# A change to a kernel

A Trainium2 kernel in raw Bass. Each change is traced through the code before it is run; then its result is given, and at the end why.

## The kernel

This version passes the check below. Parts that the changes do not touch are left out, as marked.

~~~python
from contextlib import ExitStack
import concourse.bass as bass
from concourse import mybir
def gps_layer(nc, x, src, dst, gnn_W, gnn_a, w_ql, w_qr, w_key, w_value, gate_W, gate_b, expert_W, expert_b, out):
    f32, f32r = mybir.dt.float32, mybir.dt.float32r
    f16, i32, i16 = mybir.dt.float16, mybir.dt.int32, mybir.dt.int16
    ALU, ACT, AX = mybir.AluOpType, mybir.ActivationFunctionType, mybir.AxisListType
    P = 128
    N, D = x.shape
    E = src.shape[0]
    NE = expert_b.shape[0]
    NT = (N + P - 1) // P
    KB = D // P
    HALF = 512
    NH = D // HALF
    MB = HALF // P
    ROWS = [min(P, N - t * P) for t in range(NT)]
    EP = 125
    EC = E // EP
    assert EP * EC == E
    NB = 7
    CK = 4
    GE = CK * P
    NG = (E + NT * GE) // GE
    NG += NG % 2
    NC = NG * CK
    NW = (N + 3) // 4 * 4
    NEG_SLOPE, GNN_EPS, LN_EPS, GATE_EPS, W_THRES, TOPK = 0.1, 1e-5, 1e-5, 1e-4, 0.1, 2
    NBLK = (TOPK * N + NE * P) // P
    NSLOT = NBLK + 1
    AT_ONCE = 3
    F32_MAX = 3.4028234e38
    SCOLS = [(c, min(HALF, NW - c)) for c in range(0, NW, HALF)]
    base = (nc.sbuf_base + 31) // 32 * 32
    RING, BIG, ACC, RAW, QT, SMALL = 0, 16384, 36864, 47104, 49152, 52224
    ctx = ExitStack()
    with ctx:
        def at(name, word, shape, dt=f32):
            return nc.alloc_sbuf_tensor_at(name, shape, dt, offset=base + 4 * word)
        small_at = [SMALL]
        def small(name, shape, dt=f32):
            words = 1
            for s in shape[1:]:
                words *= s
            t = at(name, small_at[0], shape, dt)
            small_at[0] += (words + 7) // 8 * 8
            assert base + 4 * small_at[0] <= nc.sbuf_usable_end
            return t
        def sem(name):
            return ctx.enter_context(nc.semaphore(name))
# ... lines 51 to 56 left out
        UPPER = [sum(KB - i for i in range(m)) * P for m in range(KB)]
        NUP = UPPER[-1] + P
        LOWER = {}
# ... lines 60 to 62 left out
        NLOW = len(LOWER) * P
# ... lines 64 to 105 left out
        HS = 8
        hot_r = at("hot_r", QT, [P, HS, P], f16)
        hot_c = at("hot_c", QT + 512, [P, HS, 2, NC], f16)
        QE = QT + 512 + HS * NC
# ... lines 110 to 120 left out
        x_in = at("x_in", QT, [P, 2, D])
# ... lines 122 to 131 left out
        EX = BIG + 3 * KB * D
# ... lines 133 to 135 left out
        y = at("y", EX + 3 * D, [P, D])
        bias = at("bias", EX + 4 * D, [P, 2, D])
        assert EX + 6 * D <= RAW
        EARLY = (SMALL - RAW) // D
        x2 = [at(f"x2_{t}", RAW + t * D if t < EARLY else RING + (t - EARLY) * D, [P, D]) for t in range(NT)]
        y_lower = [at(f"y_lower{t}", RING + (NT - EARLY + t) * D, [P, D]) for t in range(NT)]
        y_higher = [at(f"y_higher{t}", BIG + t * D, [P, D]) for t in range(NT)]
        G = RAW
        def gate(name, shape, dt=f32):
            nonlocal G
            words = 1
            for d in shape[1:]:
                words *= d
            t = at(name, G, shape, dt)
            G += (words + 7) // 8 * 8
            assert G <= SMALL
            return t
        g_p = gate("g_p", [P, NT, NE])
        g_key = gate("g_key", [P, NT, NE])
# ... lines 155 to 163 left out
        g_t = gate("g_t", [P, NT])
# ... lines 165 to 174 left out
        tok = gate("tok", [P, NT])
        valid = gate("valid", [P, NT])
        tokv = gate("tokv", [P, NT])
        tri2 = gate("tri2", [P, P])
        io16 = gate("io16", [P, P], f16)
        tok_r = gate("tok_r", [P, 2 * NT, P], f16)
        tok_c = gate("tok_c", [P, 2 * NT, NSLOT], f16)
        ident = small("ident", [P, P])
        ones = small("ones", [P, P])
        stats = small("stats", [P, 2, 6])
        mvx = small("mvx", [P, 2, 2])
# ... lines 186 to 195 left out
        d_tab = small("d_tab", [P, NC], f16)
        g_first = small("g_first", [P, NT + 1], i32)
        gb = small("gb", [P, NE])
        w12 = small("w12", [P, 2, NT])
        pos12 = small("pos12", [P, 2, NT], i32)
        bounds = small("bounds", [P, NE + 1], i32)
        tok_of = small("tok_of", [P, NSLOT], i32)
        tok_now = small("tok_now", [P, 1], i32)
        hexp = small("hexp", [P, 1])
        rank = small("rank", [P, NE])
        ps = ctx.enter_context(nc.psum_tensor("ps", [P, 8, HALF], f32))
        kv_d = nc.dram_tensor("kv_d", (D, D), f32).ap()
        mix_d = nc.dram_tensor("mix_d", (N, D), f32).ap()
        x2_d = nc.dram_tensor("x2_d", (N, D), f32).ap()
        xn2_d = nc.dram_tensor("xn2_d", (N, D), f32).ap()
        y_d = nc.dram_tensor("y_d", ((NBLK + 1) * P, D), f32).ap()
        def half(w, h):
            return w.rearrange("(k p) n -> p k n", p=P)[:, :, h * HALF:(h + 1) * HALF]
        CH = [half(w_value, 0), half(w_key, 0), half(w_key, 1), half(w_value, 1), half(w_key, 0), half(w_key, 1),
              half(w_ql, 0), half(w_qr, 0), half(w_ql, 1), half(w_qr, 1), half(kv_d, 0), half(kv_d, 1),
              half(gnn_W, 0), half(gnn_W, 1)]
        C_KV, C_W, C_EXP = 10, 12, 14
        UNITS = 4
        owner, first = [], {}
        def phase(name, owners):
            first[name] = len(owner)
            owner.extend(owners)
        G_PIECES = []
# ... lines 224 to 230 left out
        LOW_KEYS = list(LOWER)
        LOW_BANKS = [LOW_KEYS[i:i + 4] for i in range(0, len(LOW_KEYS), 4)]
# ... lines 233 to 254 left out
        def released(n):
            return (s_free_act if owner[n] == "act" else s_free_dve), owner[:n + 1].count(owner[n])
        def qt_job(t, i):
            return first["QTMIX"] + (0 if t == 0 else 4 * t - 2) + i
        def mix_job(t, h):
            return first["QTMIX"] + (4 + 4 * t if t < NT - 1 else 4 * NT - 2) + h
# ... lines 261 to 279 left out
        s_x2s = [sem(f"s_x2s{i}") for i in range(2)]
        s_var, s_sd = sem("s_var"), sem("s_sd")
        s_xn2d = [sem(f"s_xn2d{i}") for i in range(2)]
        s_gate_used, s_gate, s_gexp = sem("s_gate_used"), sem("s_gate"), sem("s_gexp")
        s_tri2, s_gtot, s_gtotp, s_toks, s_tokp, s_route = (sem(n) for n in (
            "s_tri2", "s_gtot", "s_gtotp", "s_toks", "s_tokp", "s_route"))
        s_er = [sem(f"s_er{k}") for k in range(KB)]
        s_w12 = sem("s_w12")
        s_bias = [sem(f"s_bias{i}") for i in range(2)]
        s_ehi, s_elo = sem("s_ehi"), sem("s_elo")
        s_gx, s_tok, s_tok_in, s_tr, s_lhi, s_llo, s_mm, s_ye, s_ys, s_rest = (sem(n) for n in (
            "s_gx", "s_tok", "s_tok_in", "s_tr", "s_lhi", "s_llo", "s_mm", "s_ye", "s_ys", "s_rest"))
        s_x2r, s_fin, s_finw = sem("s_x2r"), sem("s_fin"), sem("s_finw")
        s_y12 = [[sem(f"s_y12_{c}_{t}") for t in range(NT)] for c in range(2)]
        s_out = sem("s_out")
        s_chain = sem("s_chain")
        s_pool = sem("s_pool")
        block = ctx.enter_context(nc.Block())
# ... lines 298 to 303 left out
        GNN_END = gnn_job[NT - 1] + 3
        def place_chunks(phase_no, m):
            i, total = phase_no * KB + m - MB, 2 * NH * KB - MB
            if i < 0:
                return range(0)
            return range(EC * i // total, EC * (i + 1) // total)
        @block.sync
        def _(sp):
            def load_unit(u):
                c, r = divmod(u, UNITS)
                if u >= 2:
                    sp.wait_ge(s_wlo, u - 1)
                sp.dma_start(w_raw[:, u % 2], CH[c][:, 2 * r:2 * r + 2, :]).then_inc(s_raw[u % 2], 16)
# ... lines 317 to 356 left out
            for t in range(NT + 1):
                if t < NT:
                    if t >= 2:
                        sp.wait_ge(s_x2s[t % 2], 16 * (t // 2))
                    sp.dma_start(mix_in[0:ROWS[t], t % 2, :], mix_d[t * P:t * P + ROWS[t], :]).then_inc(s_mx[t % 2], 16)
                    sp.dma_start(x_in[0:ROWS[t], t % 2, :], x[t * P:t * P + ROWS[t], :]).then_inc(s_mx[t % 2], 16)
                if t == 0:
                    sp.wait_ge(s_full, first["H1"] + NT)
                    sp.dma_start(gw[:, :, :], gate_W.rearrange("(k p) e -> p k e", p=P)).then_inc(s_gw, 16)
                    sp.dma_start(gb[:, :], gate_b.rearrange("(o e) -> o e", o=1).partition_broadcast(P)).then_inc(s_gw, 16)
                if t >= 1:
                    i = t - 1
                    sp.wait_ge(s_xn2, NT + i + 1)
                    sp.dma_start(xn2_d[i * P:i * P + ROWS[i], :], xn2[0:ROWS[i], i % 2, :]).then_inc(s_xn2d[i % 2], 16)
                    sp.dma_start(x2_d[i * P:i * P + ROWS[i], :], x_in[0:ROWS[i], i % 2, :]).then_inc(s_x2s[i % 2], 16)
            def load_expert(e, running=None):
                for k in range(KB):
                    if running is not None and k == AT_ONCE:
                        sp.wait_ge(s_gx, first_block[running] * 16 + 32)
                    if e >= 1:
                        sp.wait_ge(s_elo, KB * (e - 1) + k + 1)
                    sp.dma_start(e_raw[k][:, :], expert_W[e, k * P:(k + 1) * P, :]).then_inc(s_er[k], 16)
            def load_x2(tiles):
                for t in tiles:
                    sp.dma_start(x2[t][0:ROWS[t], :], x2_d[t * P:t * P + ROWS[t], :]).then_inc(s_x2r, 16)
            def load_bias(e):
                sp.dma_start(bias[:, e % 2, :], expert_b[e:e + 1, :].partition_broadcast(P)).then_inc(s_bias[e % 2], 16)
            sp.wait_ge(s_x2, NT)
            sp.wait_ge(s_full, GNN_END)
            load_expert(0)
            load_bias(0)
            load_bias(1)
            load_expert(1)
            sp.sem_inc(s_ys, 16)
            sp.wait_ge(s_route, 1)
            first_block = [sp.value_load(bounds[0:1, e:e + 1], min_val=0, max_val=NBLK) for e in range(NE + 1)]
            for e in range(NE):
                if e + 2 < NE:
                    load_expert(e + 2, running=e)
                if 1 <= e < NE - 1:
                    load_bias(e + 1)
                if e == NE - 1:
                    sp.wait_ge(s_rest, (NBLK + 1) * 16)
                with sp.Fori(first_block[e], first_block[e + 1]) as i:
                    sp.wait_ge(s_ye, i * 2 + 4)
                    sp.dma_start(y_d[bass.ds(i * P, P), :], y[:, :]).then_inc(s_ys, 16)
                    if e < NE - 1:
                        sp.sem_inc(s_rest, 16)
                if e == 2:
                    for i in range(2):
                        sp.wait_ge(s_xn2d[i], 16 * (NT // 2))
                    with sp.Fori(first_block[NE - 1], NBLK + 1) as i:
                        sp.dma_start(y_d[bass.ds(i * P, P), :], xn2_d[0:P, :]).then_inc(s_rest, 16)
                if e == NE - 3:
                    sp.wait_ge(s_w12, 1)
                    for i in range(2):
                        sp.wait_ge(s_x2s[i], 16 * (NT // 2))
                    load_x2(range(EARLY))
                if e == NE - 2:
                    load_x2(range(EARLY, NT))
            for t in range(NT):
                sp.wait_ge(s_finw, t + 1)
                sp.dma_start(out[t * P:t * P + ROWS[t], :], x2[t][0:ROWS[t], :]).then_inc(s_out, 16)
            sp.wait_ge(s_out, 16 * NT)
        @block.gpsimd
        def _(pool):
            nc.gpsimd.memset(ident[:, :], 0.0).then_inc(s_pool, 1)
            nc.gpsimd.memset(ones[:, :], 1.0).then_inc(s_const, 1)
            pool.wait_ge(s_pool, 1)
            nc.gpsimd.affine_select(out=ident[:, :], in_=ident[:, :], compare_op=ALU.not_equal, fill=1.0,
                                    base=0, pattern=[[-1, P]], channel_multiplier=1).then_inc(s_const, 1)
            nc.gpsimd.iota(rank[:, :], [[-1, NE]], base=NE, channel_multiplier=0,
                           allow_small_or_imprecise_dtypes=True).then_inc(s_const, 1)
            nc.gpsimd.memset(tri[:, :], 0.0).then_inc(s_pool, 1)
            pool.wait_ge(s_pool, 2)
            nc.gpsimd.affine_select(out=tri[:, :], in_=tri[:, :], compare_op=ALU.is_ge, fill=1.0,
# ... lines 433 to 484 left out
            for k in range(KB):
                pool.wait_ge(s_ehi, k + 1)
                nc.gpsimd.tensor_tensor(e_lo[0][:, k, :], e_raw[k][:, :], e_hi[0][:, k, :].bitcast(f32),
                                        ALU.subtract).then_inc(s_elo, 1)
            pool.wait_ge(s_route, 1)
            for i in range(2):
                pool.wait_ge(s_xn2d[i], 16 * (NT // 2))
            n_blocks = pool.value_load(bounds[0:1, NE:NE + 1], min_val=NE, max_val=NBLK)
            def gather(i):
                nc.gpsimd.tensor_copy(tok_now[:, :], tok_of[:, bass.ds(i, 1)]).then_inc(s_tok, 1)
                pool.wait_ge(s_tok, i + 1)
                pool.sem_inc(s_tok_in, 1)
                nc.gpsimd.indirect_dma_start(out=gx[:, :], out_offset=None, in_=xn2_d,
                                             in_offset=bass.IndirectOffsetOnAxis(ap=tok_now[:, :], axis=0)).then_inc(s_gx, 16)
            def gather_y(c, rows):
                for t in range(NT):
                    nc.gpsimd.indirect_dma_start(out=rows[t][0:ROWS[t], :], out_offset=None, in_=y_d,
                                                 in_offset=bass.IndirectOffsetOnAxis(ap=pos12[0:ROWS[t], c, t:t + 1], axis=0)
                                                 ).then_inc(s_y12[c][t], 16)
            gather(0)
            with pool.Fori(1, n_blocks + 1) as i:
                pool.wait_ge(s_tr, i * 2)
                gather(i)
            last_expert = pool.value_load(bounds[0:1, NE - 1:NE], min_val=NE - 1, max_val=NBLK - 1)
            pool.wait_ge(s_ys, last_expert * 16 + 16)
            pool.sem_inc(s_tok_in, 1)
            pool.wait_ge(s_mm, last_expert * 3)
            pool.sem_inc(s_tok_in, 1)
            pool.wait_ge(s_rest, (NBLK + 1) * 16)
            gather_y(0, y_lower)
            pool.wait_ge(s_ys, n_blocks * 16 + 16)
            pool.wait_ge(s_mm, n_blocks * 3)
            pool.sem_inc(s_tok_in, 1)
            gather_y(1, y_higher)
        @block.scalar
        def _(act):
            def split_hi(u):
                c, r = divmod(u, UNITS)
                act.wait_ge(s_raw[u % 2], 16 * (u // 2 + 1))
                if u == UNITS:
                    act.wait_ge(s_pos, 1)
                if c >= 2 and r == 0 and c in ring_free:
                    act.wait_ge(s_full, ring_free[c])
                nc.scalar.copy(w_hi[c % 2][:, 2 * r:2 * r + 2, :], w_raw[:, u % 2]).then_inc(s_whi, 1)
            def evac(n, dst_ap, rows=P, cols=HALF):
                act.wait_ge(s_full, n + 1)
                i = nc.scalar.copy(dst_ap, ps[0:rows, n % NB, 0:cols])
                if owner[n] == "act":
                    i.then_inc(s_free_act, 1)
                else:
                    i.then_inc(s_hi, 1)
# ... lines 536 to 654 left out
            def expert_hi(e):
                for k in range(KB):
                    act.wait_ge(s_er[k], 16 * (e + 1))
                    nc.scalar.copy(e_hi[e % 2][:, k, :], e_raw[k][:, :]).then_inc(s_ehi, 1)
            def block_hi(i, g):
                act.wait_ge(s_tr, i * 2 + (g + 1))
                nc.scalar.copy(lt_hi[:, MB * g:MB * g + MB, :],
                               ps[:, 4 + g, :].rearrange("p (b c) -> p b c", c=P)).then_inc(s_lhi, 1)
# ... lines 663 to 681 left out
        def _(dve):
            chained = [0]
            def link(i):
                chained[0] += 1
                i.then_inc(s_chain, 1)
                dve.wait_ge(s_chain, chained[0])
            def split_lo(u):
                c, r = divmod(u, UNITS)
                dve.wait_ge(s_whi, u + 1)
                nc.vector.tensor_tensor(w_lo[c % 2][:, 2 * r:2 * r + 2, :], w_raw[:, u % 2],
                                        w_hi[c % 2][:, 2 * r:2 * r + 2, :].bitcast(f32), ALU.subtract).then_inc(s_wlo, 1)
            hi_count = [0]
            def evac_lo(n, dst_ap, src_ap, hi_ap):
                hi_count[0] += 1
                dve.wait_ge(s_hi, hi_count[0])
                nc.vector.tensor_tensor(dst_ap, src_ap, hi_ap.bitcast(f32), ALU.subtract).then_inc(s_free_dve, 1)
            def norm_stats(t):
                w, v = ROWS[t], mvx[0:ROWS[t], t % 2, :]
                dve.wait_ge(s_x[t], 16)
                for g in range(2):
                    i = nc.vector.bn_stats(stats[0:w, g, :], acc[0:w, t, g * HALF:(g + 1) * HALF])
                link(i)
                link(nc.vector.bn_aggr(v, stats[0:w, :, :].rearrange("p a b -> p (a b)")))
                nc.vector.tensor_copy(mean[0:w, t:t + 1], v[:, 0:1])
                nc.vector.tensor_scalar(v[:, 1:2], v[:, 1:2], LN_EPS, None, ALU.add).then_inc(s_var, 1)
                dve.wait_ge(s_var, t + 1)
            def normalise(t):
                w = ROWS[t]
                dve.wait_ge(s_sd, t + 1)
                link(nc.vector.reciprocal(nt2[0:w, :], sdx[0:w, t % 2:t % 2 + 1]))
                link(nc.vector.scalar_tensor_tensor(nt1[0:w, :], nt2[0:w, :], nt2[0:w, :], mvx[0:w, t % 2, 1:2], ALU.mult, ALU.mult))
                link(nc.vector.tensor_scalar(nt1[0:w, :], nt1[0:w, :], -0.5, 1.5, ALU.mult, ALU.add))
                link(nc.vector.tensor_tensor(rstd[0:w, t:t + 1], nt1[0:w, :], nt2[0:w, :], ALU.mult))
                nc.vector.tensor_scalar(acc[0:w, t, :], acc[0:w, t, :], mean[0:w, t:t + 1], rstd[0:w, t:t + 1],
                                        ALU.subtract, ALU.mult).then_inc(s_xn, 1)
# ... lines 717 to 728 left out
            V = nc.vector
            def gram_lo(i):
                m, lo, w = G_PIECES[i]
                off, n = UPPER[m] + lo - m * P, first["G"] + i
                evac_lo(n, gu_lo[:, off:off + w], ps[:, n % NB, 0:w], gu_hi[:, off:off + w])
# ... lines 734 to 779 left out
            def place_hot(j):
                if j >= HS:
                    dve.wait_ge(s_ph_used, j - HS + 1)
                s = j % HS
                V.tensor_scalar(hot_r[e_, s, :], iota16[e_, 0:P], pos_lo[e_, j:j + 1], None, ALU.is_equal)
                for i, v in enumerate((src1, dlo)):
                    last = V.tensor_scalar(hot_c[e_, s, i, :], iota16[e_, :], pos_hi[e_, j:j + 1], v[e_, j:j + 1],
                                           ALU.is_equal, ALU.mult)
                last.then_inc(s_ph, 1)
# ... lines 789 to 840 left out
            def mix_out(t):
                w = ROWS[t]
                for h in range(NH):
                    n = mix_job(t, h)
                    dve.wait_ge(s_full, n + 1)
                    nc.vector.tensor_copy(acc[0:w, t, h * HALF:(h + 1) * HALF], ps[0:w, n % NB, :]).then_inc(s_free_dve, 1)
# ... lines 847 to 875 left out
            def scores(t):
                z = att[:, t % 2]
                if t == 0:
                    dve.wait_ge(s_free_act, released(first["AL"] + len(SCOLS) - 1)[1])
                if t >= 2:
                    dve.wait_ge(s_atthi, t - 1)
                    dve.wait_ge(s_attlo, t - 1)
                    dve.wait_ge(s_sum, t - 1)
                link(nc.vector.tensor_tensor(z, al_bc[:, t * P:(t + 1) * P].unsqueeze(1).to_broadcast([P, NT, P]),
                                             ar[:, :].unsqueeze(2).to_broadcast([P, NT, P]), ALU.add))
                nc.vector.scalar_tensor_tensor(z, z, NEG_SLOPE, z, ALU.mult, ALU.max).then_inc(s_z, 1)
# ... lines 887 to 902 left out
            def weights(t):
                w, z = ROWS[t], att[:, t % 2]
                dve.wait_ge(s_e, t + 1)
                nc.vector.scalar_tensor_tensor(z[:, :, 0:w], z[:, :, 0:w], F32_MAX, cnt[:, :, t * P:t * P + w],
                                               ALU.min, ALU.mult).then_inc(s_att, 1)
# ... lines 908 to 954 left out
            def over_experts(v):
                return v.unsqueeze(2).to_broadcast([P, NT, NE])
            def over_tiles(v):
                return v.unsqueeze(1).to_broadcast([P, NT, NE])
# ... lines 959 to 963 left out
            S = sc[:, :, :]
# ... lines 965 to 968 left out
            def choose(pick, scores):
                link(V.tensor_tensor(g_key[:, :, :], scores, over_experts(g_m[:, :]), ALU.is_ge))
                link(V.tensor_tensor(g_key[:, :, :], g_key[:, :, :], over_tiles(rank[:, :]), ALU.mult))
                link(V.tensor_reduce(g_t[:, :], g_key[:, :, :], AX.X, ALU.max))
                link(V.tensor_tensor(pick, g_key[:, :, :], over_experts(g_t[:, :]), ALU.is_equal))
# ... lines 974 to 976 left out
            choose(g_two[:, :, :], g_s2[:, :, :])
            V.tensor_scalar(valid[:, :], tok[:, :], float(N), None, ALU.is_lt)
            link(V.tensor_tensor(g_mask[:, :, :], g_one[:, :, :], g_two[:, :, :], ALU.add))
            V.tensor_tensor(tokv[:, :], tok[:, :], valid[:, :], ALU.mult)
            link(V.tensor_tensor(g_in[:, :, :], g_mask[:, :, :].rearrange("p t e -> p e t"),
                                 valid[:, :].unsqueeze(1).to_broadcast([P, NE, NT]), ALU.mult))
            flat2 = g_in[:, :, :].rearrange("p a b -> p (a b)")
            link(V.tensor_tensor_scan(g_run[:, :, :].rearrange("p a b -> p (a b)"), flat2, flat2, 0.0, ALU.add, ALU.max))
            link(V.memset(g_ends[:, :], 0.0))
            link(V.tensor_copy(g_ends[:, 1:NE + 1], g_run[:, :, NT - 1]))
            V.tensor_tensor(g_tot[:, :], g_ends[:, 1:NE + 1], g_ends[:, 0:NE], ALU.subtract).then_inc(s_gtot, 1)
            dve.wait_ge(s_gtotp, 1)
            link(V.tensor_scalar(g_nbi[:, :], ps[:, 7, NE:2 * NE], float(P - 1), None, ALU.add))
# ... lines 990 to 1011 left out
            for c in range(2):
                C2 = slice(c * NT, (c + 1) * NT)
                V.tensor_tensor(tok_r[:, C2, :], io16[:, :].unsqueeze(1).to_broadcast([P, NT, P]),
                                p_lo[:, c, :].unsqueeze(2).to_broadcast([P, NT, P]), ALU.is_equal)
                link(V.tensor_tensor(tok_c[:, C2, :], io16[:, 0:NSLOT].unsqueeze(1).to_broadcast([P, NT, NSLOT]),
                                     p_hi[:, c, :].unsqueeze(2).to_broadcast([P, NT, NSLOT]), ALU.is_equal))
                V.tensor_tensor(tok_c[:, C2, :], tok_c[:, C2, :], tokv[:, :].unsqueeze(2).to_broadcast([P, NT, NSLOT]),
                                ALU.mult).then_inc(s_toks, 1)
            dve.wait_ge(s_tokp, 1)
            V.tensor_copy(tok_of[:, :], ps[:, 7, 0:NSLOT]).then_inc(s_route, 1)
            dve.sem_inc(s_ye, 2)
            def expert_lo(e):
                for k in range(KB):
                    dve.wait_ge(s_ehi, KB * e + k + 1)
                    V.tensor_tensor(e_lo[e % 2][:, k, :], e_raw[k][:, :], e_hi[e % 2][:, k, :].bitcast(f32),
                                    ALU.subtract).then_inc(s_elo, 1)
            def block_lo(i, g):
                dve.wait_ge(s_lhi, i * 2 + (g + 1))
                V.tensor_tensor(lt_lo[:, MB * g:MB * g + MB, :], ps[:, 4 + g, :].rearrange("p (b c) -> p b c", c=P),
                                lt_hi[:, MB * g:MB * g + MB, :].bitcast(f32), ALU.subtract).then_inc(s_llo, 1)
            for g in range(2):
                block_lo(0, g)
            dve.wait_ge(s_gexp, 1)
            link(V.tensor_reduce(g_t[:, :], g_p[:, :, :], AX.X, ALU.add))
            link(V.reciprocal(g_t[:, :], g_t[:, :]))
            link(V.tensor_tensor(g_p[:, :, :], g_p[:, :, :], over_experts(g_t[:, :]), ALU.mult))
            link(V.tensor_scalar(g_p[:, :, :], g_p[:, :, :], W_THRES, None, ALU.max))
            for c, pick in enumerate((g_one, g_two)):
                link(V.tensor_tensor(g_key[:, :, :], g_p[:, :, :], pick[:, :, :], ALU.mult))
                link(V.tensor_reduce(w12[:, c, :], g_key[:, :, :], AX.X, ALU.add))
            link(V.tensor_tensor(g_t[:, :], w12[:, 0, :], w12[:, 1, :], ALU.add))
            link(V.reciprocal(g_t[:, :], g_t[:, :]))
            link(V.tensor_scalar(g_t[:, :], g_t[:, :], 1.0 / TOPK, None, ALU.mult))
            V.tensor_tensor(w12[:, :, :], w12[:, :, :], g_t[:, :].unsqueeze(1).to_broadcast([P, 2, NT]), ALU.mult).then_inc(s_w12, 1)
            first_block = [dve.value_load(bounds[0:1, e:e + 1], min_val=0, max_val=NBLK) for e in range(NE + 1)]
            for e in range(NE):
                if e + 1 < NE:
                    expert_lo(e + 1)
                dve.wait_ge(s_bias[e % 2], 16 * (e // 2 + 1))
                with dve.Fori(first_block[e], first_block[e + 1]) as i:
                    block_lo(i + 1, 0)
                    dve.wait_ge(s_ys, i * 16 + 16)
                    for h in range(NH):
                        c = slice(h * HALF, (h + 1) * HALF)
                        dve.wait_ge(s_mm, i * 3 + (2 + h))
                        V.tensor_tensor(y[:, c], ps[:, h, :], bias[:, e % 2, c], ALU.add).then_inc(s_ye, 1)
                    block_lo(i + 1, 1)
            dve.wait_ge(s_x2r, 16 * NT)
            for t in range(NT):
                v = x2[t][0:ROWS[t], :]
                dve.wait_ge(s_y12[0][t], 16)
                V.scalar_tensor_tensor(v, y_lower[t][0:ROWS[t], :], w12[0:ROWS[t], 0, t:t + 1], v, ALU.mult, ALU.add).then_inc(s_fin, 1)
            for t in range(NT):
                v = x2[t][0:ROWS[t], :]
                dve.wait_ge(s_fin, t + 1)
                dve.wait_ge(s_y12[1][t], 16)
                V.scalar_tensor_tensor(v, y_higher[t][0:ROWS[t], :], w12[0:ROWS[t], 1, t:t + 1], v, ALU.mult, ALU.add).then_inc(s_finw, 1)
        @block.tensor
        def _(pe):
            def bank_free(n):
                if n >= NB:
                    pe.wait_ge(*released(n - NB))
            def chunk_ready(c):
                pe.wait_ge(s_wlo, UNITS * (c + 1))
            def three(o, lh, ll, rh, rl, k, last_k):
                nc.tensor.matmul(o, lh, rh, start=(k == 0), stop=False)
                nc.tensor.matmul(o, lh, rl, start=False, stop=False)
                return nc.tensor.matmul(o, ll, rh, start=False, stop=(k == last_k))
            def gram_piece(i, t):
                m, lo, w = G_PIECES[i]
                r = ROWS[t]
                a, b = (v[0:r, t, m * P:(m + 1) * P] for v in (xn_hi, xn_lo))
                c, d = (v[0:r, t, lo:lo + w] for v in (xn_hi, xn_lo))
                last = three(ps[:, i % NB, 0:w], a, b, c, d, t, NT - 1)
                if t == NT - 1:
                    last.then_inc(s_full, 1)
# ... lines 1088 to 1108 left out
            def place_edges(j):
                pe.wait_ge(s_ph, j + 1)
                if j == 0:
                    pe.wait_ge(s_pos, 1)
                s = j % HS
                nc.tensor.matmul(ps[:, 7, 0:2 * NC], hot_r[0:EP, s, :], hot_c[0:EP, s, :, :].rearrange("p a b -> p (a b)"),
                                 start=(j == 0), stop=(j == EC - 1)).then_inc(s_ph_used, 1)
            def gram(k, m, part):
                if k <= m:
                    off = UPPER[k] + (m - k) * P
                    return (gu_hi, gu_lo)[part][:, off:off + P]
                off = LOWER[(k, m)]
                return (gl_hi, gl_lo)[part][:, off:off + P]
# ... lines 1122 to 1150 left out
            def transposes(n, tile, g, w):
                for b in range(MB):
                    last = nc.tensor.transpose(ps[:, n % NB, b * P:b * P + w], tile[0:w, (MB * g + b) * P:(MB * g + b + 1) * P],
                                               ident[0:w, 0:w])
                last.then_inc(s_full, 1)
# ... lines 1156 to 1161 left out
            def nodes_times_chunk(c, name, start_job):
                for t in range(NT):
                    n, w = start_job + t, ROWS[t]
                    bank_free(n)
                    for k in range(KB):
                        if t == 0 and k % 2 == 0:
                            pe.wait_ge(s_wlo, UNITS * c + k // 2 + 1)
                        last = three(ps[0:w, n % NB, :], xt_hi[:, k, t * P:t * P + w], xt_lo[:, k, t * P:t * P + w],
                                     w_hi[c % 2][:, k, :], w_lo[c % 2][:, k, :], k, KB - 1)
                    last.then_inc(s_full, 1)
# ... lines 1172 to 1175 left out
            def q_transposes(t):
                pe.wait_ge(*released(first["QR1"] + t))
                for g in range(2):
                    n = qt_job(t, g)
                    bank_free(n)
                    transposes(n, acc[:, t, :], g, ROWS[t])
# ... lines 1182 to 1274 left out
            def block_transposes(g):
                for b in range(MB):
                    k = MB * g + b
                    last = nc.tensor.transpose(ps[:, 4 + g, b * P:(b + 1) * P], gx[:, k * P:(k + 1) * P], ident[:, :])
                last.then_inc(s_tr, 1)
            pe.wait_ge(s_route, 1)
            first_block = [pe.value_load(bounds[0:1, e:e + 1], min_val=0, max_val=NBLK) for e in range(NE + 1)]
            pe.wait_ge(s_gx, 16)
            for g in range(2):
                block_transposes(g)
            for e in range(NE):
                pe.wait_ge(s_elo, KB * (e + 1))
                with pe.Fori(first_block[e], first_block[e + 1]) as i:
                    for g in range(2):
                        pe.wait_ge(s_llo, i * 2 + (g + 1))
                        for h in range(NH):
                            c = slice(h * HALF, (h + 1) * HALF)
                            if g == 0:
                                pe.wait_ge(s_ye, i * 2 + (1 + h))
                            for k in range(MB * g, MB * g + MB):
                                last = three(ps[:, h, :], lt_hi[:, k, :], lt_lo[:, k, :], e_hi[e % 2][:, k, c], e_lo[e % 2][:, k, c],
                                             k, KB - 1)
                            if g == 1 or h == 1:
                                last.then_inc(s_mm, 1)
                        if g == 0:
                            pe.wait_ge(s_gx, i * 16 + 32)
                        block_transposes(g)
_INS = ["x", "src", "dst", "L0_gnn_W", "L0_gnn_a", "L0_mix_w_query_left", "L0_mix_w_query_right", "L0_mix_w_key",
        "L0_mix_w_value", "L0_ffn_gate_W", "L0_ffn_gate_b", "L0_ffn_expert_W", "L0_ffn_expert_b"]
def kernel(**inputs):
    import numpy as np
    import concourse.bacc as bacc
    from concourse.bass_utils import run_bass_kernel_spmd
    nc = bacc.Bacc("TRN2", target_bir_lowering=False, num_devices=1)
    arrays, args = {}, []
    for name in _INS:
        a = np.ascontiguousarray(inputs[name])
        arrays["in_" + name] = a
        args.append(nc.dram_tensor("in_" + name, a.shape, mybir.dt.from_np(a.dtype), kind="ExternalInput").ap())
    y = nc.dram_tensor("out_0", inputs["x"].shape, mybir.dt.float32, kind="ExternalOutput").ap()
    gps_layer(nc, *args, y)
    r = run_bass_kernel_spmd(nc, [arrays], core_ids=[0])
    return r.results[0]["out_0"]
~~~

## The check

Each version is built for the chip and then run in the instruction-level simulator with its race detector on. The run must end, and the outputs must be finite and agree with the reference within bounds. A version can fail by a data race, a semaphore race, a deadlock, NaN or inf, wrong values, a read of memory that it has not written, or a refusal by the build. The simulator fills memory that was never written with NaN and refuses most reads of bytes that still belong to an earlier tile.

## Change 1, to the kernel above

~~~diff
--- before.py
+++ after.py
@@ -3,7 +3,7 @@
 from concourse import mybir
 def gps_layer(nc, x, src, dst, gnn_W, gnn_a, w_ql, w_qr, w_key, w_value, gate_W, gate_b, expert_W, expert_b, out):
     f32, f32r = mybir.dt.float32, mybir.dt.float32r
-    f16, i32, i16 = mybir.dt.float16, mybir.dt.int32, mybir.dt.int16
+    f16, bf16, i32, i16 = mybir.dt.float16, mybir.dt.bfloat16, mybir.dt.int32, mybir.dt.int16
     ALU, ACT, AX = mybir.AluOpType, mybir.ActivationFunctionType, mybir.AxisListType
     P = 128
     N, D = x.shape
@@ -42,6 +42,8 @@
             words = 1
             for s in shape[1:]:
                 words *= s
+            if dt == f16:
+                words = (words + 1) // 2
             t = at(name, small_at[0], shape, dt)
             small_at[0] += (words + 7) // 8 * 8
             assert base + 4 * small_at[0] <= nc.sbuf_usable_end
@@ -136,19 +138,18 @@
         y = at("y", EX + 3 * D, [P, D])
         bias = at("bias", EX + 4 * D, [P, 2, D])
         assert EX + 6 * D <= RAW
-        EARLY = (SMALL - RAW) // D
-        x2 = [at(f"x2_{t}", RAW + t * D if t < EARLY else RING + (t - EARLY) * D, [P, D]) for t in range(NT)]
-        y_lower = [at(f"y_lower{t}", RING + (NT - EARLY + t) * D, [P, D]) for t in range(NT)]
-        y_higher = [at(f"y_higher{t}", BIG + t * D, [P, D]) for t in range(NT)]
+        res = at("res", SMALL - D, [P, D])
         G = RAW
         def gate(name, shape, dt=f32):
             nonlocal G
             words = 1
             for d in shape[1:]:
                 words *= d
+            if dt in (f16, bf16):
+                words = (words + 1) // 2
             t = at(name, G, shape, dt)
             G += (words + 7) // 8 * 8
-            assert G <= SMALL
+            assert G <= SMALL - D
             return t
         g_p = gate("g_p", [P, NT, NE])
         g_key = gate("g_key", [P, NT, NE])
@@ -179,6 +180,12 @@
         io16 = gate("io16", [P, P], f16)
         tok_r = gate("tok_r", [P, 2 * NT, P], f16)
         tok_c = gate("tok_c", [P, 2 * NT, NSLOT], f16)
+        tok_s = gate("tok_s", [P, 2 * NT, NSLOT], bf16)
+        tok_w = gate("tok_w", [P, 2 * NT, 3, NSLOT], bf16)
+        w_part = gate("w_part", [P, 3, 2 * NT], bf16)
+        w_rest = gate("w_rest", [P, 2 * NT])
+        slot_f = gate("slot_f", [P, NSLOT])
+        slot_e = gate("slot_e", [P, NSLOT])
         ident = small("ident", [P, P])
         ones = small("ones", [P, P])
         stats = small("stats", [P, 2, 6])
@@ -196,19 +203,21 @@
         d_tab = small("d_tab", [P, NC], f16)
         g_first = small("g_first", [P, NT + 1], i32)
         gb = small("gb", [P, NE])
-        w12 = small("w12", [P, 2, NT])
+        w12 = small("w12", [P, 2 * NT])
         pos12 = small("pos12", [P, 2, NT], i32)
         bounds = small("bounds", [P, NE + 1], i32)
         tok_of = small("tok_of", [P, NSLOT], i32)
+        row_of = small("row_of", [P, NSLOT], i32)
+        w_slot = small("w_slot", [P, NSLOT])
         tok_now = small("tok_now", [P, 1], i32)
+        row_now = small("row_now", [P, 1], i32)
+        row_put = small("row_put", [P, 1], i32)
         hexp = small("hexp", [P, 1])
         rank = small("rank", [P, NE])
         ps = ctx.enter_context(nc.psum_tensor("ps", [P, 8, HALF], f32))
         kv_d = nc.dram_tensor("kv_d", (D, D), f32).ap()
         mix_d = nc.dram_tensor("mix_d", (N, D), f32).ap()
-        x2_d = nc.dram_tensor("x2_d", (N, D), f32).ap()
         xn2_d = nc.dram_tensor("xn2_d", (N, D), f32).ap()
-        y_d = nc.dram_tensor("y_d", ((NBLK + 1) * P, D), f32).ap()
         def half(w, h):
             return w.rearrange("(k p) n -> p k n", p=P)[:, :, h * HALF:(h + 1) * HALF]
         CH = [half(w_value, 0), half(w_key, 0), half(w_key, 1), half(w_value, 1), half(w_key, 0), half(w_key, 1),
@@ -284,14 +293,13 @@
         s_tri2, s_gtot, s_gtotp, s_toks, s_tokp, s_route = (sem(n) for n in (
             "s_tri2", "s_gtot", "s_gtotp", "s_toks", "s_tokp", "s_route"))
         s_er = [sem(f"s_er{k}") for k in range(KB)]
-        s_w12 = sem("s_w12")
+        s_wtab, s_wsum, s_wslot = sem("s_wtab"), sem("s_wsum"), sem("s_wslot")
         s_bias = [sem(f"s_bias{i}") for i in range(2)]
         s_ehi, s_elo = sem("s_ehi"), sem("s_elo")
-        s_gx, s_tok, s_tok_in, s_tr, s_lhi, s_llo, s_mm, s_ye, s_ys, s_rest = (sem(n) for n in (
-            "s_gx", "s_tok", "s_tok_in", "s_tr", "s_lhi", "s_llo", "s_mm", "s_ye", "s_ys", "s_rest"))
-        s_x2r, s_fin, s_finw = sem("s_x2r"), sem("s_fin"), sem("s_finw")
-        s_y12 = [[sem(f"s_y12_{c}_{t}") for t in range(NT)] for c in range(2)]
-        s_out = sem("s_out")
+        s_gx, s_tok, s_tr, s_lhi, s_llo, s_mm, s_ye = (sem(n) for n in (
+            "s_gx", "s_tok", "s_tr", "s_lhi", "s_llo", "s_mm", "s_ye"))
+        s_passed = sem("s_passed")
+        s_row, s_put, s_res, s_sum2, s_sc = sem("s_row"), sem("s_put"), sem("s_res"), sem("s_sum2"), sem("s_sc")
         s_chain = sem("s_chain")
         s_pool = sem("s_pool")
         block = ctx.enter_context(nc.Block())
@@ -368,7 +376,7 @@
                     i = t - 1
                     sp.wait_ge(s_xn2, NT + i + 1)
                     sp.dma_start(xn2_d[i * P:i * P + ROWS[i], :], xn2[0:ROWS[i], i % 2, :]).then_inc(s_xn2d[i % 2], 16)
-                    sp.dma_start(x2_d[i * P:i * P + ROWS[i], :], x_in[0:ROWS[i], i % 2, :]).then_inc(s_x2s[i % 2], 16)
+                    sp.dma_start(out[i * P:i * P + ROWS[i], :], x_in[0:ROWS[i], i % 2, :]).then_inc(s_x2s[i % 2], 16)
             def load_expert(e, running=None):
                 for k in range(KB):
                     if running is not None and k == AT_ONCE:
@@ -376,9 +384,6 @@
                     if e >= 1:
                         sp.wait_ge(s_elo, KB * (e - 1) + k + 1)
                     sp.dma_start(e_raw[k][:, :], expert_W[e, k * P:(k + 1) * P, :]).then_inc(s_er[k], 16)
-            def load_x2(tiles):
-                for t in tiles:
-                    sp.dma_start(x2[t][0:ROWS[t], :], x2_d[t * P:t * P + ROWS[t], :]).then_inc(s_x2r, 16)
             def load_bias(e):
                 sp.dma_start(bias[:, e % 2, :], expert_b[e:e + 1, :].partition_broadcast(P)).then_inc(s_bias[e % 2], 16)
             sp.wait_ge(s_x2, NT)
@@ -387,37 +392,18 @@
             load_bias(0)
             load_bias(1)
             load_expert(1)
-            sp.sem_inc(s_ys, 16)
             sp.wait_ge(s_route, 1)
             first_block = [sp.value_load(bounds[0:1, e:e + 1], min_val=0, max_val=NBLK) for e in range(NE + 1)]
-            for e in range(NE):
+            for e in range(NE - 1):
                 if e + 2 < NE:
                     load_expert(e + 2, running=e)
-                if 1 <= e < NE - 1:
+                if e >= 1:
+                    sp.wait_ge(s_ye, first_block[e] * 2 + 2)
                     load_bias(e + 1)
-                if e == NE - 1:
-                    sp.wait_ge(s_rest, (NBLK + 1) * 16)
-                with sp.Fori(first_block[e], first_block[e + 1]) as i:
-                    sp.wait_ge(s_ye, i * 2 + 4)
-                    sp.dma_start(y_d[bass.ds(i * P, P), :], y[:, :]).then_inc(s_ys, 16)
-                    if e < NE - 1:
-                        sp.sem_inc(s_rest, 16)
-                if e == 2:
-                    for i in range(2):
-                        sp.wait_ge(s_xn2d[i], 16 * (NT // 2))
-                    with sp.Fori(first_block[NE - 1], NBLK + 1) as i:
-                        sp.dma_start(y_d[bass.ds(i * P, P), :], xn2_d[0:P, :]).then_inc(s_rest, 16)
-                if e == NE - 3:
-                    sp.wait_ge(s_w12, 1)
-                    for i in range(2):
-                        sp.wait_ge(s_x2s[i], 16 * (NT // 2))
-                    load_x2(range(EARLY))
-                if e == NE - 2:
-                    load_x2(range(EARLY, NT))
-            for t in range(NT):
-                sp.wait_ge(s_finw, t + 1)
-                sp.dma_start(out[t * P:t * P + ROWS[t], :], x2[t][0:ROWS[t], :]).then_inc(s_out, 16)
-            sp.wait_ge(s_out, 16 * NT)
+            sp.wait_ge(s_sc, first_block[NE] * 16 + 16)
+            sp.sem_inc(s_passed, 1)
+            for i in range(2):
+                sp.wait_ge(s_x2s[i], 16 * (NT // 2))
         @block.gpsimd
         def _(pool):
             nc.gpsimd.memset(ident[:, :], 0.0).then_inc(s_pool, 1)
@@ -489,33 +475,38 @@
             pool.wait_ge(s_route, 1)
             for i in range(2):
                 pool.wait_ge(s_xn2d[i], 16 * (NT // 2))
-            n_blocks = pool.value_load(bounds[0:1, NE:NE + 1], min_val=NE, max_val=NBLK)
+            first_block = [pool.value_load(bounds[0:1, e:e + 1], min_val=0, max_val=NBLK) for e in range(NE + 1)]
             def gather(i):
                 nc.gpsimd.tensor_copy(tok_now[:, :], tok_of[:, bass.ds(i, 1)]).then_inc(s_tok, 1)
                 pool.wait_ge(s_tok, i + 1)
-                pool.sem_inc(s_tok_in, 1)
+                pool.sem_inc(s_passed, 1)
                 nc.gpsimd.indirect_dma_start(out=gx[:, :], out_offset=None, in_=xn2_d,
                                              in_offset=bass.IndirectOffsetOnAxis(ap=tok_now[:, :], axis=0)).then_inc(s_gx, 16)
-            def gather_y(c, rows):
-                for t in range(NT):
-                    nc.gpsimd.indirect_dma_start(out=rows[t][0:ROWS[t], :], out_offset=None, in_=y_d,
-                                                 in_offset=bass.IndirectOffsetOnAxis(ap=pos12[0:ROWS[t], c, t:t + 1], axis=0)
-                                                 ).then_inc(s_y12[c][t], 16)
             gather(0)
-            with pool.Fori(1, n_blocks + 1) as i:
-                pool.wait_ge(s_tr, i * 2)
-                gather(i)
-            last_expert = pool.value_load(bounds[0:1, NE - 1:NE], min_val=NE - 1, max_val=NBLK - 1)
-            pool.wait_ge(s_ys, last_expert * 16 + 16)
-            pool.sem_inc(s_tok_in, 1)
-            pool.wait_ge(s_mm, last_expert * 3)
-            pool.sem_inc(s_tok_in, 1)
-            pool.wait_ge(s_rest, (NBLK + 1) * 16)
-            gather_y(0, y_lower)
-            pool.wait_ge(s_ys, n_blocks * 16 + 16)
-            pool.wait_ge(s_mm, n_blocks * 3)
-            pool.sem_inc(s_tok_in, 1)
-            gather_y(1, y_higher)
+            pool.wait_ge(s_wslot, 1)
+            pool.dma_start(res[:, :], out[0:P, :]).then_inc(s_sc, 16)
+            for e in range(NE):
+                pool.wait_ge(s_sc, first_block[e] * 16 + 16)
+                pool.sem_inc(s_passed, 1)
+                with pool.Fori(first_block[e], first_block[e + 1]) as i:
+                    nc.gpsimd.tensor_copy(row_now[:, :], row_of[:, bass.ds(i, 1)]).then_inc(s_row, 1)
+                    pool.wait_ge(s_row, i + 1)
+                    pool.sem_inc(s_passed, 1)
+                    nc.gpsimd.indirect_dma_start(out=res[:, :], out_offset=None, in_=out,
+                                                 in_offset=bass.IndirectOffsetOnAxis(ap=row_now[:, :], axis=0),
+                                                 bounds_check=N - 1, oob_is_err=False).then_inc(s_res, 16)
+                    pool.wait_ge(s_tr, i * 2 + 4)
+                    gather(i + 1)
+                    pool.wait_ge(s_ye, i * 2 + 3)
+                    pool.sem_inc(s_passed, 1)
+                    nc.gpsimd.tensor_copy(row_put[:, :], row_of[:, bass.ds(i, 1)]).then_inc(s_put, 1)
+                    pool.wait_ge(s_put, i + 1)
+                    pool.sem_inc(s_passed, 1)
+                    pool.wait_ge(s_sum2, i + 1)
+                    pool.sem_inc(s_passed, 1)
+                    nc.gpsimd.indirect_dma_start(out=out, out_offset=bass.IndirectOffsetOnAxis(ap=row_put[:, :], axis=0),
+                                                 in_=y[:, :], in_offset=None,
+                                                 bounds_check=N - 1, oob_is_err=False).then_inc(s_sc, 16)
         @block.scalar
         def _(act):
             def split_hi(u):
@@ -977,7 +968,7 @@
             choose(g_two[:, :, :], g_s2[:, :, :])
             V.tensor_scalar(valid[:, :], tok[:, :], float(N), None, ALU.is_lt)
             link(V.tensor_tensor(g_mask[:, :, :], g_one[:, :, :], g_two[:, :, :], ALU.add))
-            V.tensor_tensor(tokv[:, :], tok[:, :], valid[:, :], ALU.mult)
+            V.scalar_tensor_tensor(tokv[:, :], tok[:, :], 1.0, valid[:, :], ALU.add, ALU.mult)
             link(V.tensor_tensor(g_in[:, :, :], g_mask[:, :, :].rearrange("p t e -> p e t"),
                                  valid[:, :].unsqueeze(1).to_broadcast([P, NE, NT]), ALU.mult))
             flat2 = g_in[:, :, :].rearrange("p a b -> p (a b)")
@@ -1013,12 +1004,13 @@
                 C2 = slice(c * NT, (c + 1) * NT)
                 V.tensor_tensor(tok_r[:, C2, :], io16[:, :].unsqueeze(1).to_broadcast([P, NT, P]),
                                 p_lo[:, c, :].unsqueeze(2).to_broadcast([P, NT, P]), ALU.is_equal)
-                link(V.tensor_tensor(tok_c[:, C2, :], io16[:, 0:NSLOT].unsqueeze(1).to_broadcast([P, NT, NSLOT]),
+                link(V.tensor_tensor(tok_s[:, C2, :], io16[:, 0:NSLOT].unsqueeze(1).to_broadcast([P, NT, NSLOT]),
                                      p_hi[:, c, :].unsqueeze(2).to_broadcast([P, NT, NSLOT]), ALU.is_equal))
-                V.tensor_tensor(tok_c[:, C2, :], tok_c[:, C2, :], tokv[:, :].unsqueeze(2).to_broadcast([P, NT, NSLOT]),
+                V.tensor_tensor(tok_c[:, C2, :], tok_s[:, C2, :], tokv[:, :].unsqueeze(2).to_broadcast([P, NT, NSLOT]),
                                 ALU.mult).then_inc(s_toks, 1)
             dve.wait_ge(s_tokp, 1)
-            V.tensor_copy(tok_of[:, :], ps[:, 7, 0:NSLOT]).then_inc(s_route, 1)
+            link(V.tensor_scalar(slot_f[:, :], ps[:, 7, 0:NSLOT], -1.0, None, ALU.add))
+            V.tensor_scalar(tok_of[:, :], slot_f[:, :], 0.0, None, ALU.max).then_inc(s_route, 1)
             dve.sem_inc(s_ye, 2)
             def expert_lo(e):
                 for k in range(KB):
@@ -1029,8 +1021,6 @@
                 dve.wait_ge(s_lhi, i * 2 + (g + 1))
                 V.tensor_tensor(lt_lo[:, MB * g:MB * g + MB, :], ps[:, 4 + g, :].rearrange("p (b c) -> p b c", c=P),
                                 lt_hi[:, MB * g:MB * g + MB, :].bitcast(f32), ALU.subtract).then_inc(s_llo, 1)
-            for g in range(2):
-                block_lo(0, g)
             dve.wait_ge(s_gexp, 1)
             link(V.tensor_reduce(g_t[:, :], g_p[:, :, :], AX.X, ALU.add))
             link(V.reciprocal(g_t[:, :], g_t[:, :]))
@@ -1038,11 +1028,28 @@
             link(V.tensor_scalar(g_p[:, :, :], g_p[:, :, :], W_THRES, None, ALU.max))
             for c, pick in enumerate((g_one, g_two)):
                 link(V.tensor_tensor(g_key[:, :, :], g_p[:, :, :], pick[:, :, :], ALU.mult))
-                link(V.tensor_reduce(w12[:, c, :], g_key[:, :, :], AX.X, ALU.add))
-            link(V.tensor_tensor(g_t[:, :], w12[:, 0, :], w12[:, 1, :], ALU.add))
+                link(V.tensor_reduce(w12[:, c * NT:(c + 1) * NT], g_key[:, :, :], AX.X, ALU.add))
+            link(V.tensor_tensor(g_t[:, :], w12[:, 0:NT], w12[:, NT:2 * NT], ALU.add))
             link(V.reciprocal(g_t[:, :], g_t[:, :]))
             link(V.tensor_scalar(g_t[:, :], g_t[:, :], 1.0 / TOPK, None, ALU.mult))
-            V.tensor_tensor(w12[:, :, :], w12[:, :, :], g_t[:, :].unsqueeze(1).to_broadcast([P, 2, NT]), ALU.mult).then_inc(s_w12, 1)
+            for c in range(2):
+                last = V.tensor_tensor(w12[:, c * NT:(c + 1) * NT], w12[:, c * NT:(c + 1) * NT], g_t[:, :], ALU.mult)
+            link(last)
+            link(V.tensor_copy(w_part[:, 0, :], w12[:, :]))
+            link(V.tensor_tensor(w_rest[:, :], w12[:, :], w_part[:, 0, :], ALU.subtract))
+            link(V.tensor_copy(w_part[:, 1, :], w_rest[:, :]))
+            link(V.tensor_tensor(w_rest[:, :], w_rest[:, :], w_part[:, 1, :], ALU.subtract))
+            link(V.tensor_copy(w_part[:, 2, :], w_rest[:, :]))
+            for j in range(3):
+                last = V.tensor_tensor(tok_w[:, :, j, :], tok_s[:, :, :],
+                                       w_part[:, j, :].unsqueeze(2).to_broadcast([P, 2 * NT, NSLOT]), ALU.mult)
+            last.then_inc(s_wtab, 1)
+            link(V.tensor_scalar(slot_e[:, :], slot_f[:, :], 0.0, 8192.0, ALU.is_lt, ALU.mult))
+            V.tensor_tensor(row_of[:, :], slot_f[:, :], slot_e[:, :], ALU.add)
+            for g in range(2):
+                block_lo(0, g)
+            dve.wait_ge(s_wsum, 1)
+            V.tensor_reduce(w_slot[:, :], ps[:, 7, 0:3 * NSLOT].rearrange("p (j s) -> p s j", j=3), AX.X, ALU.add).then_inc(s_wslot, 1)
             first_block = [dve.value_load(bounds[0:1, e:e + 1], min_val=0, max_val=NBLK) for e in range(NE + 1)]
             for e in range(NE):
                 if e + 1 < NE:
@@ -1050,22 +1057,16 @@
                 dve.wait_ge(s_bias[e % 2], 16 * (e // 2 + 1))
                 with dve.Fori(first_block[e], first_block[e + 1]) as i:
                     block_lo(i + 1, 0)
-                    dve.wait_ge(s_ys, i * 16 + 16)
+                    dve.wait_ge(s_sc, i * 16 + 16)
                     for h in range(NH):
                         c = slice(h * HALF, (h + 1) * HALF)
                         dve.wait_ge(s_mm, i * 3 + (2 + h))
                         V.tensor_tensor(y[:, c], ps[:, h, :], bias[:, e % 2, c], ALU.add).then_inc(s_ye, 1)
                     block_lo(i + 1, 1)
-            dve.wait_ge(s_x2r, 16 * NT)
-            for t in range(NT):
-                v = x2[t][0:ROWS[t], :]
-                dve.wait_ge(s_y12[0][t], 16)
-                V.scalar_tensor_tensor(v, y_lower[t][0:ROWS[t], :], w12[0:ROWS[t], 0, t:t + 1], v, ALU.mult, ALU.add).then_inc(s_fin, 1)
-            for t in range(NT):
-                v = x2[t][0:ROWS[t], :]
-                dve.wait_ge(s_fin, t + 1)
-                dve.wait_ge(s_y12[1][t], 16)
-                V.scalar_tensor_tensor(v, y_higher[t][0:ROWS[t], :], w12[0:ROWS[t], 1, t:t + 1], v, ALU.mult, ALU.add).then_inc(s_finw, 1)
+                    dve.wait_ge(s_res, i * 16 + 16)
+                    dve.wait_ge(s_ye, i * 2 + 4)
+                    V.scalar_tensor_tensor(y[:, :], y[:, :], w_slot[:, bass.ds(i, 1)], res[:, :],
+                                           ALU.mult, ALU.add).then_inc(s_sum2, 1)
         @block.tensor
         def _(pe):
             def bank_free(n):
@@ -1282,6 +1283,11 @@
             pe.wait_ge(s_gx, 16)
             for g in range(2):
                 block_transposes(g)
+            pe.wait_ge(s_wtab, 1)
+            for c in range(2 * NT):
+                last = nc.tensor.matmul(ps[:, 7, 0:3 * NSLOT], tok_r[:, c, :], tok_w[:, c, :, :].rearrange("p a b -> p (a b)"),
+                                        start=(c == 0), stop=(c == 2 * NT - 1))
+            last.then_inc(s_wsum, 1)
             for e in range(NE):
                 pe.wait_ge(s_elo, KB * (e + 1))
                 with pe.Fori(first_block[e], first_block[e + 1]) as i:
@@ -1298,7 +1304,9 @@
                                 last.then_inc(s_mm, 1)
                         if g == 0:
                             pe.wait_ge(s_gx, i * 16 + 32)
-                        block_transposes(g)
+                            pe.wait_ge(s_llo, i * 2 + 2)
+                            for b in range(2):
+                                block_transposes(b)
 _INS = ["x", "src", "dst", "L0_gnn_W", "L0_gnn_a", "L0_mix_w_query_left", "L0_mix_w_query_right", "L0_mix_w_key",
         "L0_mix_w_value", "L0_ffn_gate_W", "L0_ffn_gate_b", "L0_ffn_expert_W", "L0_ffn_expert_b"]
 def kernel(**inputs):
~~~

### Trace

1. The diff, hunk by hunk.
 - dtypes: adds `bf16`. `small` and `gate` now halve the words of 16-bit tiles.
 - Tiles `x2`, `y_lower` and `y_higher` go. `res` appears at `SMALL - D`, and the gate limit drops to `SMALL - D`.
 - Gate tiles `tok_s`, `tok_w`, `w_part`, `w_rest`, `slot_f` and `slot_e` are new. Small tiles `row_of`, `w_slot`, `row_now` and `row_put` are new, and `w12` becomes flat.
 - DRAM `x2_d` and `y_d` go.
 - Semaphores: `s_w12`, `s_tok_in`, `s_ys`, `s_rest`, `s_x2r`, `s_fin`, `s_finw`, `s_y12` and `s_out` go. `s_wtab`, `s_wsum`, `s_wslot`, `s_passed`, `s_row`, `s_put`, `s_res`, `s_sum2` and `s_sc` come.
 - SP: x2 tiles are stored straight into `out`. The y stores and final loops go, and bias loads wait on `s_ye`.
 - Pool: one loop per expert gathers `res` from `out`, gathers the next `gx`, and scatters `y` into `out`.
 - DVE: tokens are stored plus one, weights are split in three bf16 parts, `row_of` is built, and each block gets a weighted sum.
 - PE: a weight matmul into bank 7. Both transpose groups move under `g == 0`.

2. Space. D = `NH * HALF` = `KB * P`, which with KB = 8 gives D = 1024. The gate area is 51200 - 47104 = 4096 words. Several gate tiles and N are not printed, so the total cannot be formed. Halving `tok_r`, `tok_c` and `io16` offsets the new tiles. No failure is shown here.

3. Token table. `tokv` = (tok + 1) * valid, so an empty slot sums to 0 and `slot_f` is -1. `tok_of` = max(slot_f, 0) stays in range. `row_of` = slot_f + 8192 for an empty slot, which is 8191. With `bounds_check=N - 1, oob_is_err=False` such rows are skipped. Real rows of one block belong to one expert, so a token appears once in a block and the scatter has unique destinations. `slot_f` is followed by `link`, and `slot_e` by `link` before `row_of`. This closes.

4. Bank 7. DVE reads `ps[:, 7, 0:NSLOT]` into `slot_f` before it reaches `last.then_inc(s_wtab, 1)`. PE waits `s_wtab` before the weight matmuls. DVE reads bank 7 again after `s_wsum`. The group starts with `start=(c == 0)` and nothing else opens in the bank. Pool sees `row_of` through `s_wslot`, a later DVE instruction; DVE is in order and held by `s_wsum`. The first read of `w_slot` by DVE itself comes after many waited instructions. No fault.

5. Is the first read of `out` ordered after SP's x2 stores? Pool waits only `s_xn2d` and `s_wslot`. SP's loop waits `s_x2s[t % 2]` for tiles up to NT - 3, so tiles NT - 2 and NT - 1 depend on another wait. `x_in` sits at QT = 49152, inside the gate area 47104 to 51200, so gate writes past QT would need the x2 stores finished. The lines that may hold that wait are left out. This remains a possible race, not an established one.

6. Initial state of the expert loop. `gather(0)` raises `s_gx` to 16. PE waits `s_gx >= 16` and runs `block_transposes(0)` and `(1)`. Each call ends in `last.then_inc(s_tr, 1)`, so `s_tr` = 2. `block_hi` waits `i * 2 + (g + 1)`, which is 1 and 2 for block 0, so the count starts at zero. DVE sets `s_ye` to 2 by `sem_inc`.

7. PE, block i = 0, g = 0. `s_llo >= 1` is met by `block_lo(0, 0)`. `s_ye >= 1` and `>= 2` are met. The g = 0 matmuls run and `s_mm` becomes 1. Then come `pe.wait_ge(s_gx, i * 16 + 32)`, needing 32, and `pe.wait_ge(s_llo, i * 2 + 2)`, needing 2. Only after both do the two transposes of block 1 run and bring `s_tr` to 4.

8. Pool, block i = 0. The plain load of `res` brings `s_sc` to 16 and the wait `first_block[0] * 16 + 16` = 16 passes. The row copy gives `s_row` = 1, and the gather of `res` is issued. Next is `pool.wait_ge(s_tr, i * 2 + 4)`, needing 4. Only then does `gather(i + 1)` run, the instruction that lifts `s_gx` from 16 to 32.

9. Is there another source for either count? `s_gx` is incremented only inside `gather`, and calls are `gather(0)` and `gather(i + 1)`. `s_tr` is incremented only in `block_transposes`: two calls before the loop, then those behind the `s_gx` wait. So PE holds at `s_gx` = 16 wanting 32, and Pool holds at `s_tr` = 2 wanting 4. Each needs the other's next instruction.

10. Comparison of the index with the removed loop: it ran `pool.wait_ge(s_tr, i * 2)` with `gather(i)`, so for block 1 the threshold was 2. In the new indexing `gather(i + 1)` corresponds to `i * 2 + 2`. The new constant 4 is one block too high. Were the cycle to start at a later block i, the same relation would hold: PE has given 2i + 2, Pool wants 2i + 4. It does not depend on timing.

11. Others stop too: DVE waits in `block_lo(1, 0)` for `s_lhi`, which needs `s_tr` 3. SP waits on `s_gx` or on the final `s_sc`. Nobody breaks the cycle.

12. Moving the group 1 transposes ahead of the g = 1 matmuls. Does `block_hi(i + 1, 1)` overwrite `lt_hi[:, 4:8]` while those matmuls read it? `s_tr` no longer covers them. The ACT loop is left out. The `s_mm` increment at g = 0, h = 1 has no printed wait of its own value, so an ACT wait on `s_mm` is plausible. In any case execution never reaches the transposes of block 1.

13. Weighing. The cycle of steps 7 to 9 is certain at the first block on every schedule. The `out` ordering of step 5 could come earlier, but rests on omitted lines, and the overlap of `x_in` with the gate area makes a hidden wait likely. The `lt_hi` question lies behind the hang. The forecast is that PE and Pool wait on each other for ever in block 0.

Verdict before the run: it deadlocks (chance of passing: 3 in 100).

### Result

The version deadlocked.

~~~text
DeadlockException: Deadlock detected!
simulate(): machine quiescent with 7 timeline(s) still parked — deadlock:
  Core 0: PL waits for PE, PE waits for PL.
  The program has branches, so an instruction said to be still to come may never run.
  Core 0: PL is stuck at I-11962 (FusedRegOps, just before kernel.py:480): s_tr (Sem190) is 2 and must be >= 4. PE I-11320 (Matmult, kernel.py:1279) would add 1, but comes 4 instructions after I-11316, where PE is stuck; 15 more instructions would add to it.
  Core 0: PE is stuck at I-11316 (EventSemaphore, just before kernel.py:1279): s_gx (Sem188) is 16 and must be >= 32. PL I-1053 (DMACopy, kernel.py:483) would add 16, but comes 5 instructions after I-11962, where PL is stuck; 7 more instructions would add to it.
  Core 0: SP is stuck at I-576 (EventSemaphore, just before kernel.py:386): s_gx (Sem188) is 16 and must be >= 32. PL I-1053 (DMACopy, kernel.py:483) would add 16, but comes 5 instructions after I-11962, where PL is stuck; 7 more instructions would add to it.
  Core 0: DVE is stuck at I-5345 (TensorTensor, kernel.py:1022): s_lhi (Sem191) is 2 and must be >= 3. ACT I-2269 (TensorCopy, kernel.py:652) would add 1, but ACT is stuck at it; 15 more instructions would add to it.
  Core 0: ACT is stuck at I-2269 (TensorCopy, kernel.py:652): s_tr (Sem190) is 2 and must be >= 3. PE I-11320 (Matmult, kernel.py:1279) would add 1, but comes 4 instructions after I-11316, where PE is stuck; 15 more instructions would add to it.
~~~

## Trying a fix

Steps 7 to 10 found this fault. The message has PL at `s_tr` 2 wanting 4 and PE at `s_gx` 16 wanting 32. A repair can use the threshold at which block i has left `gx`, `i * 2 + 2`. Lowering Pool's threshold keeps PE's early transposes.

~~~diff
--- before.py
+++ after.py
@@ -496,5 +496,5 @@
                                                  in_offset=bass.IndirectOffsetOnAxis(ap=row_now[:, :], axis=0),
                                                  bounds_check=N - 1, oob_is_err=False).then_inc(s_res, 16)
-                    pool.wait_ge(s_tr, i * 2 + 4)
+                    pool.wait_ge(s_tr, i * 2 + 2)
                     gather(i + 1)
                     pool.wait_ge(s_ye, i * 2 + 3)
~~~

With 2 already reached, Pool issues `gather(1)`, and PE gets 32 and transposes block 1. The wait still covers the last read of `gx` and, through PE's own `s_gx` wait, the previous read of `tok_now`. One risk that the hang hid remains: `lt_hi` group 1 needs a wait on `s_mm` in ACT's loop, likely there, since no printed line waits for the g = 0 count. It weighs less than the cure. Chance of passing: 83 in 100.

The patched version passed the check.

The pass confirms that `i * 2 + 2` breaks the cycle, as tried in a single edit. The patch cures the fault and keeps the change's early transposes. It gives up only the wait for block i + 1's transposes before the fetch, which could not be had there. PE's `s_gx` wait was no place to mend: its transposes read what that gather brings. The forecast's ACT wait on `s_mm` was a guess at left-out lines. A wait for the g = 0 count, `i * 3 + 1`, would not cover group 1 of `lt_hi`, whose last read raises `s_mm` to `i * 3 + 3`. The patched version was not run on a chip.

## Why change 1 failed

A buffer is free for the next fetch once its present contents have been read, so the threshold before a fetch must count the block whose contents the fetch overwrites, with the single `gx` the block before, never the fetched block itself. The old loop kept this by pairing `pool.wait_ge(s_tr, i * 2)` with `gather(i)`; the change moved the index of the gather on by one and that of the wait by two.

The waits are real semaphore waits, so a chip would hang too (not run): the Trainium skill, under Debugging Trainium Hangs, lists an unsatisfiable set of waits as a cause of hangs.

The trace in hindsight. The verdict was right. Steps 7 to 10 decided it, and step 10 named the threshold that the passing patch uses. Step 11's account of DVE also matches the message.

Step 9 is false in "Each needs the other's next instruction": PE's Matmult comes 4 instructions after its stuck one, and Pool's DMACopy 5 after its own. Step 5 is false in "Pool waits only `s_xn2d` and `s_wslot`": before that read of `out` Pool also waits on `s_ehi`, `s_route` and `s_tok`.

Step 5 (stores into `out`) and step 12 (`lt_hi`) rested on left-out lines. The patched version keeps the printed waits of both, and its pass shows that the checker found no race there; it says nothing of the chip. Step 2 formed no total, and its doubt on space is settled, since the version was built and ran.

To carry over. When a software pipeline's prefetch is re-indexed between two engines, put the first-trip semaphore values beside each wait and check that the buffer-free threshold belongs to the block that last used the buffer, which with one buffer is the block before the one being fetched.
